# A change to a kernel

A Trainium2 kernel in raw Bass. Each change is traced through the code before it is run; then its result is given, and at the end why.

## The kernel

This version passes the check below. Parts that the changes do not touch are left out, as marked.

~~~python
from contextlib import ExitStack
import numpy as np
import concourse.bass as bass
from concourse import mybir
F32 = mybir.dt.float32
F32R = mybir.dt.float32r
I32 = mybir.dt.int32
U32 = mybir.dt.uint32
ALU = mybir.AluOpType
ACT = mybir.ActivationFunctionType
AX = mybir.AxisListType
P = 128
LN_EPS = 1e-5
GATE_EPS = 1e-6
class Count:
    def __init__(self, sem):
        self.sem, self.n = sem, 0
    def up(self, ins):
        self.n += 1
        ins.then_inc(self.sem, 1)
    def settle(self, eng, ins):
        self.up(ins)
        eng.wait_ge(self.sem, self.n)
def build_program(nc, x, Wq, bq, Wk, bk, Wv, bv, Wo, bo, layerscale, gate_w, expert_bias, w_up, w_down, out):
    B, S, D = x.shape
    E, I, _ = w_up.shape
    assert D == P and S % 512 == 0 and I == 512
    BT = S // P
    NT = B * BT
    HALVES = 2
    HT = NT // HALVES
# ... lines 32 to 39 stand in the diff
    LOG_S = float(np.log(np.float32(S)))
    K_SCALE = float(1.0 / np.sqrt(np.float32(D)))
    xs = [nc.dram_tensor(f"sorted_x{h}", [FT * P, D], F32, kind="Internal").ap() for h in range(HALVES)]
    ys = [nc.dram_tensor(f"sorted_y{h}", [FT * P, D], F32, kind="Internal").ap() for h in range(HALVES)]
    x_t = x.rearrange("b (t p) d -> p (b t) d", p=P)
    out_t = out.rearrange("b (t p) d -> p (b t) d", p=P)
    with ExitStack() as ctx:
        def sb(name, shape, dt=F32):
            return ctx.enter_context(nc.sbuf_tensor(name, shape, dt))
        def sem(name):
            return ctx.enter_context(nc.semaphore(name))
        X = sb("X", [P, NT, D])
        XN2 = sb("XN2", [P, NT, D])
        wup_hi = sb("wup_hi", [P, E * I], F32R)
        wup_lo = sb("wup_lo", [P, E * I], F32R)
        wdn = sb("wdn", [P, E * IC * 2 * D], F32R)
# ... lines 56 to 59 left out
        w_o = sb("w_o", [P, P])
        b_row = sb("b_row", [P, 6, P])
# ... lines 62 to 65 left out
        ident = sb("ident", [P, P])
        ones = sb("ones", [P, P])
        before = sb("before", [P, P])
        zeros = sb("zeros", [P, 2, D])
        neg_log_s = sb("neg_log_s", [P, 1])
        xn = sb("xn", [P, BT, D])
# ... lines 72 to 76 left out
        QK = sb("QK", [P, BT, 2, P])
        V = sb("V", [P, 2, BT, D])
        probs = sb("probs", [P, 2, S])
# ... lines 80 to 86 stand in the diff
        mv_n = sb("mv_n", [P, BT, 2])
        ss_qk = sb("ss_qk", [P, 2, BT])
        ss_p = sb("ss_p", [P, BT])
        r_x = sb("r_x", [P, BT])
# ... lines 91 to 96 stand in the diff
        thr = sb("thr", [P, HT])
        tix = sb("tix", [P, FT])
        m1 = sb("m1", [P, HT])
# ... lines 100 to 114 left out
        exf = sb("exf", [P, FT])
        exp_packed = sb("exp_packed", [P, FT])
        experts = sb("experts", [P, HALVES, FT], I32)
# ... lines 118 to 140 stand in the diff
        up_loaded = [sem(f"up_loaded{i}") for i in range(2)]
        dn_loaded = [sem(f"dn_loaded{i}") for i in range(2)]
        cleared = sem("cleared")
# ... lines 144 to 147 left out
        act_drained = sem("act_drained")
        dve_drained = sem("dve_drained")
        scores_done = sem("scores_done")
        probs_ready = sem("probs_ready")
        pv_done = sem("pv_done")
        oT_ready = sem("oT_ready")
# ... lines 154 to 164 left out
        xn2_ready = sem("xn2_ready")
        exp_in = sem("exp_in")
        exp_out = sem("exp_out")
# ... lines 168 to 174 stand in the diff
        up_done = sem("up_done")
        hid_ready = sem("hid_ready")
        hT_done = sem("hT_done")
        hhi_ready = sem("hhi_ready")
# ... lines 179 to 203 stand in the diff
        NJ = B * BT
        for J in range(NJ):
            b, j = divmod(J, BT)
# ... lines 207 to 212 left out
            if b > HB and (b - 1) % HB == 0 and j == 1:
                plan.append(("step", J, ("rt", (b - 1) // HB - 1, 0)))
# ... lines 215 to 223 stand in the diff
        number = {s: n for n, s in enumerate(steps)}
        act_at, dve_at, na, nd = {}, {}, 0, 0
# ... lines 226 to 235 left out
        def _(sp):
# ... lines 237 to 243 left out
            for b in range(1, B):
                sp.dma_start(X[:, b * BT:(b + 1) * BT, :], x_t[:, b * BT:(b + 1) * BT, :]).then_inc(x_loaded[b], 16)
            sp.wait_ge(consts, 4)
            for h in range(HALVES):
                sp.dma_start(xs[h].rearrange("(p r) d -> p r d", p=P), zeros[:, 0:1, :].to_broadcast([P, FT, D])).then_inc(cleared, 16)
            for e in range(E):
                if e >= 2:
# ... lines 251 to 281 stand in the diff
        def _(pool):
            own = Count(s_pool)
# ... lines 284 to 297 left out
            def rsqrt(dst, src, scale, n):
                own.settle(pool, pool.tensor_scalar(nv[:, 0:n], src, scale, LN_EPS, ALU.mult, ALU.add))
                own.settle(pool, pool.tensor_scalar(dst.bitcast(I32), nv[:, 0:n].bitcast(I32), -0.5, float(0x5f3759df), ALU.mult, ALU.add))
                own.settle(pool, pool.tensor_scalar(nh[:, 0:n], nv[:, 0:n], -0.5, None, ALU.mult))
                for _ in range(3):
                    own.settle(pool, pool.tensor_tensor(ntm[:, 0:n], dst, nh[:, 0:n], ALU.mult))
                    own.settle(pool, pool.tensor_tensor(ntm[:, 0:n], dst, ntm[:, 0:n], ALU.mult))
                    own.settle(pool, pool.tensor_scalar(ntm[:, 0:n], ntm[:, 0:n], 1.5, None, ALU.add))
                    own.settle(pool, pool.tensor_tensor(dst, dst, ntm[:, 0:n], ALU.mult))
# ... lines 307 to 322 left out
            def scatter(h, t_from, t_to):
                if t_from == 0:
                    if h == 0:
                        pool.wait_ge(cleared, 16 * HALVES)
                    pool.wait_ge(xn2_ready, (h + 1) * HB)
                    pool.wait_ge(routed, h + 1)
                for t in range(t_from, t_to):
                    for k in range(TOPK):
                        pool.indirect_dma_start(xs[h][:, :], bass.IndirectOffsetOnAxis(ap=slots[:, h, k, t:t + 1], axis=0),
                                                XN2[:, h * HT + t, :], None).then_inc(scattered[h], 16)
# ... lines 333 to 343 stand in the diff
                                                bass.IndirectOffsetOnAxis(ap=slots[:, h, k, g * BT % HT + t:g * BT % HT + t + 1], axis=0)
                                                ).then_inc(gathered[g], 16)
# ... lines 346 to 348 left out
            for b in range(B):
# ... lines 350 to 359 left out
                if b == B - 1:
                    scatter(0, 3, HT)
# ... lines 362 to 369 stand in the diff
            def act_step(s):
                kind, b, g = s
                W = bank(s)
# ... lines 373 to 386 left out
                elif kind == "wd":
                    act.activation(wdn_parts(b)[:, :, 0, :], W.rearrange("p (c h) -> p c h", h=D), ACT.Copy).then_inc(act_drained, 1)
# ... lines 389 to 391 left out
            def scale_q(b):
                act.wait_ge(rk_ready, b + 1)
# ... lines 394 to 399 stand in the diff
                if what == "scores":
                    b, j = divmod(J, BT)
                    if J == 0:
                        act.wait_ge(consts, 4)
                    act.wait_ge(scores_done, J + 1)
                    if J >= 2:
                        act.wait_ge(pv_done, J - 1)
                    act.activation(probs[:, J % 2, :], psS[:, J % 2, :], ACT.Sigmoid, bias=neg_log_s[:, 0:1],
                                   scale=K_SCALE).then_inc(probs_ready, 1)
                elif what == "pv":
                    if J % BT == BT - 1:
                        act.wait_ge(pv_done, J + 1)
# ... lines 412 to 458 stand in the diff
            def split3(dst, lhs, rhs, start=True, stop=True):
                pe.matmul(dst, lhs[0], rhs[0], start=True, stop=False)
                pe.matmul(dst, lhs[0], rhs[1], start=False, stop=False)
                return pe.matmul(dst, lhs[1], rhs[0], start=False, stop=True)
            def pe_step(s):
                kind, b, g = s
                W = bank(s)
                if number[s] >= 2:
                    last = steps[number[s] - 2]
# ... lines 468 to 535 left out
            def pv(J):
                b, j = divmod(J, BT)
                pe.wait_ge(probs_ready, J + 1)
                if j == 0 and b > 0:
                    pe.wait_ge(oT_ready, b)
                for g in range(QG):
# ... lines 542 to 613 stand in the diff
            def stats(dst_mv, src, base_t):
                for t in range(BT):
                    ins = dve.bn_stats(bst[:, t, :], src[:, base_t + t, :])
                own.settle(dve, ins)
                for t in range(BT):
                    ins = dve.bn_aggr(dst_mv[:, t, :], bst[:, t, :])
                return ins
# ... lines 621 to 641 left out
            def centre(dst, src, i, width=P):
                own.settle(dve, dve.tensor_reduce(wsum[:, i:i + 1], src, AX.X, ALU.add))
                own.settle(dve, dve.tensor_scalar(wsum[:, i:i + 1], wsum[:, i:i + 1], -1.0 / P, None, ALU.mult))
                ins = dve.tensor_scalar(dst, src, wsum[:, i:i + 1], None, ALU.add)
                return ins
            def dve_step(s):
                kind, b, g = s
                W = bank(s)
# ... lines 650 to 652 left out
                if "A" in READERS[kind]:
                    dve.wait_ge(act_drained, act_at[s])
                cols = slice(g * 512, (g + 1) * 512)
                if kind == "wa":
                    dve.wait_ge(row_loaded, 16 * 6)
# ... lines 658 to 667 stand in the diff
                    own.settle(dve, centre(b_row[:, 1, :], b_row[:, 1, :], 5))
                    dve.engine_nop().then_inc(weights_ready, 1)
                    return
                if kind == "gt":
                    dve.tensor_copy(gate_T[:, :], W[:, 0:E]).then_inc(dve_drained, 1)
                elif kind == "qkv":
                    if g == 0 and b > 0:
                        dve.wait_ge(step_done, number[("kT", b - 1, 1)] + 1)
                        dve.wait_ge(rk_ready, b)
                        if b >= 2:
                            dve.wait_ge(pv_done, BT * (b - 1))
                    dve.tensor_tensor(QK[:, g, :, :], W[:, 0:2 * P].rearrange("p (a d) -> p a d", a=2), b_row[:, 0:2, :], ALU.add)
# ... lines 680 to 688 stand in the diff
                                      ).then_inc(dve_drained, 1)
                elif kind == "kT":
                    dve.tensor_tensor(kT_lo[:, b % 2, cols], W, kT_hi[:, b % 2, cols].bitcast(F32), ALU.subtract
                                      ).then_inc(dve_drained, 1)
                elif kind == "wd":
                    dve.tensor_tensor(wdn_parts(b)[:, :, 1, :], W.rearrange("p (c h) -> p c h", h=D), wdn_parts(b)[:, :, 0, :].bitcast(F32),
                                      ALU.subtract).then_inc(dve_drained, 1)
                elif kind == "wu":
                    e = slice(b * I, (b + 1) * I)
                    dve.tensor_tensor(wup_lo[:, e], W, wup_hi[:, e].bitcast(F32), ALU.subtract).then_inc(dve_drained, 1)
                elif kind == "pj":
                    bias = b_row[:, 3:4, :].to_broadcast([P, GT, D])
                    ins = dve.tensor_tensor(proj[:, g * GT:(g + 1) * GT, :], W.rearrange("p (t d) -> p t d", d=D), bias, ALU.add)
# ... lines 702 to 710 stand in the diff
                    ins = dve.tensor_tensor(L[:, b * BT:(b + 1) * BT, :], W[:, 0:BT * E].rearrange("p (t e) -> p t e", e=E), bias, ALU.add)
                    ins.then_inc(dve_drained, 1)
                    dve.wait_ge(dve_drained, dve_at[s])
# ... lines 714 to 716 left out
            def residual(b):
                dve.wait_ge(rp_ready, b + 1)
                for t in range(BT):
                    T = b * BT + t
                    ins = dve.scalar_tensor_tensor(out=X[:, T, :], in0=proj[:, t, :], scalar=r_p[:, t:t + 1], in1=X[:, T, :],
# ... lines 722 to 753 left out
            def route_slots(h, W):
# ... lines 755 to 767 left out
                own.settle(dve, dve.tensor_tensor(ext[:, :, :], endt[:, :].unsqueeze(1).to_broadcast([P, FT, E]),
                                                  tix[:, :].unsqueeze(2).to_broadcast([P, FT, E]), ALU.is_le))
# ... lines 770 to 777 stand in the diff
                own.settle(dve, dve.tensor_tensor(ra[:, :, :], ra[:, :, :], incl[:, :, :].rearrange("p e t -> p t e"), ALU.add))
                own.settle(dve, dve.tensor_tensor(ra[:, :, :], ra[:, :, :], over_t(base[:, :]), ALU.add))
                for k in range(TOPK):
                    own.settle(dve, dve.tensor_tensor(rb[:, :, :], ra[:, :, :], oh[k][:, :, :], ALU.mult))
# ... lines 782 to 787 stand in the diff
                if s is not None and s[0] == "nT" and s[2] == 0:
                    norm_n(s[1])
# ... lines 790 to 800 left out
                        residual(s[1])
                if what == "scores" and J % BT == 3 and J // BT + 2 < B:
# ... lines 803 to 879 stand in the diff
    import numpy as _np
    import concourse.bacc as _bacc
# ... lines 882 to 885 left out
    for name in _INS:
        a = _np.ascontiguousarray(inputs[name])
        arrays[f"in_{name}_dram"] = a
        args.append(nc.dram_tensor(f"in_{name}_dram", a.shape, _mybir.dt.from_np(a.dtype), kind="ExternalInput").ap())
    shape = inputs['L0_attn_x'].shape
    args.append(nc.dram_tensor("out_0_dram", shape, _mybir.dt.float32, kind="ExternalOutput").ap())
# ... lines 892 to 894 left out
~~~

## The check

Each version is built for the chip and then run in the instruction-level simulator with its race detector on. The run must end, and the outputs must be finite and agree with the reference within bounds. A version can fail by a data race, a semaphore race, a deadlock, NaN or inf, wrong values, a read of memory that it has not written, or a refusal by the build. The simulator fills memory that was never written with NaN and refuses most reads of bytes that still belong to an earlier tile. The race detector takes semaphore waits and drains, with what follows from them, as order. Queue order serves between TensorE's matmuls and transposes, except in the row-tile case below; on another engine it does not order a compute instruction's write after an earlier compute instruction's read, whatever the distance. It also counts as data races, when nothing orders them, two engines on one PSUM bank and 32-partition quadrant, reads included; two matmuls from different row tiles of one tiling mode into one bank and quadrant; and two Pool instructions in which different Q7 cores both read or both write the same 16 partitions, the cores being counted from each operand's start partition. A wait on an engine's compute instruction covers its earlier compute instructions. Most reads of SBUF or PSUM bytes last written under another tensor's name are refused, padding included.

## Change 1, to the kernel above

~~~diff
--- before.py
+++ after.py
@@ -32,8 +32,12 @@
     HB = B // HALVES
     TOPK = 2
     FT = (HT * P * TOPK + E * (P - 1)) // P
-    LOOPS = (FT - 4) // 2
-    AHEAD = 6
+    STEPS = FT + 3
+    PEEL = (13, 5)
+    UNROLL = 4
+    FINAL_FROM = 17
+    LOOPS = [(FT - 6 - PEEL[0]) // UNROLL, (FINAL_FROM - PEEL[1]) // UNROLL]
+    PACK = UNROLL + 3
     IC = I // P
     QG = S // 512
     GT = 512 // P
@@ -80,7 +84,7 @@
         oT = sb("oT", [P, S])
         proj = sb("proj", [P, BT, D])
         xn2T = xnT
-        scrap = sb("scrap", [P, P])
+        scrap = sb("scrap", [P, GT, P])
         L = sb("L", [P, NT, E])
         bst = sb("bst", [P, BT, 6])
         mv_x = sb("mv_x", [P, BT, 2])
@@ -91,6 +95,8 @@
         r_qk = sb("r_qk", [P, 2, BT])
         r_p = sb("r_p", [P, BT])
         r_n = sb("r_n", [P, BT])
+        mv_f = sb("mv_f", [P, BT, 2])
+        r_f = sb("r_f", [P, 2, BT])
         nv, nh, ntm = (sb(n, [P, 2 * BT]) for n in ("newton_v", "newton_h", "newton_t"))
         desc = sb("desc", [P, E])
         seg = sb("seg", [P, E * HT])
@@ -118,23 +124,23 @@
         gates = sb("gates", [P, HALVES, TOPK, HT])
         slots_f = sb("slots_f", [P, HT])
         slots = sb("slots", [P, HALVES, TOPK, HT], U32)
-        xin = sb("xin", [P, 2, D])
+        xin = sb("xin", [P, 4, D])
         xT_hi = sb("xT_hi", [P, 2, P], F32R)
         xT_lo = sb("xT_lo", [P, 2, P], F32R)
         hid = probs[:, 0, :].rearrange("p (a i) -> p a i", a=2)
         hT_hi = kT_hi[:, 0, :].rearrange("p (a i) -> p a i", a=2)
         hT_lo = kT_lo[:, 0, :].rearrange("p (a i) -> p a i", a=2)
-        yo = sb("yo", [P, 2, D])
+        yo = sb("yo", [P, 4, D])
         G = [QK, V[:, :, :, :].rearrange("p a t d -> p (a t d)").rearrange("p (t k d) -> p t k d", k=TOPK, d=D)]
         fo = proj
-        fz = oT[:, :].rearrange("p (t d) -> p t d", d=D)
+        fz = [oT[:, :].rearrange("p (t d) -> p t d", d=D), xn[:, :, :]]
         psS = ctx.enter_context(nc.psum_tensor("psS", [P, 2, S], F32))
         psO = ctx.enter_context(nc.psum_tensor("psO", [P, S], F32))
         psW = ctx.enter_context(nc.psum_tensor("psW", [P, 2, 512], F32))
         psU = psS[:, 0, :].rearrange("p (a n) -> p a n", a=2)
         psH = psS[:, 1, :].rearrange("p (a n) -> p a n", a=2)
-        psX = psO[:, :].rearrange("p (a n) -> p a n", a=2)
-        psY = psW
+        psX = psO[:, 0:P]
+        psY = psO[:, 512:512 + 2 * D]
         x_loaded = [sem(f"x_loaded{b}") for b in range(B)]
         w_loaded = sem("w_loaded")
         row_loaded = sem("row_loaded")
@@ -168,7 +174,7 @@
         chosen_ready = sem("chosen_ready")
         routed = sem("routed")
         scattered = [sem(f"scattered{h}") for h in range(HALVES)]
-        xin_loaded = [sem(f"xin_loaded{i}") for i in range(2)]
+        xin_loaded = [sem(f"xin_loaded{i}") for i in range(4)]
         xT_done = sem("xT_done")
         xhi_ready = sem("xhi_ready")
         xlo_ready = sem("xlo_ready")
@@ -179,25 +185,27 @@
         hlo_ready = sem("hlo_ready")
         down_done = sem("down_done")
         yo_ready = sem("yo_ready")
-        y_stored = [sem(f"y_stored{i}") for i in range(2)]
+        y_stored = [sem(f"y_stored{i}") for i in range(4)]
         gathered = [sem(f"gathered{g}") for g in range(NT // BT)]
         mixed0 = sem("mixed0")
-        f_in = sem("f_in")
-        f_norm = sem("f_norm")
-        g_free = sem("g_free")
+        mixed = sem("mixed")
+        f_stats = sem("f_stats")
+        rf_ready = sem("rf_ready")
+        f_scaled = sem("f_scaled")
+        f_added = sem("f_added")
         final_ready = sem("final_ready")
         stored = [sem(f"stored{g}") for g in range(NT // BT)]
         s_dve, s_act, s_pool = sem("dve_own"), sem("act_own"), sem("pool_own")
         def front(b):
-            return {0: [("xT", b, 0), ("xT", b, 1)],
-                    1: [("qkv", b, 0), ("qkv", b, 1)], 2: [("qkv", b, 2), ("qkv", b, 3)],
-                    3: [("qkv", b, 4), ("qkv", b, 5)], 4: [("qkv", b, 6), ("qkv", b, 7)],
-                    6: [("qT", b, 0), ("kT", b, 0)], 7: [("qT", b, 1), ("kT", b, 1)]}
+            return {0: [("xT", b, 0), ("xT", b, 1)], 1: [("qkv", b, t) for t in range(0, 3)],
+                    2: [("qkv", b, t) for t in range(3, 6)], 3: [("qkv", b, t) for t in range(6, BT)],
+                    5: [("qT", b, 0), ("kT", b, 0)], 6: [("qT", b, 1), ("kT", b, 1)]}
         def back(b):
-            return {2: [("pj", b, 0), ("pj", b, 1)], 5: [("nT", b, 0), ("nT", b, 1)], 6: [("lg", b, 0)]}
+            return {1: [("pj", b, 0)], 2: [("pj", b, 1)], 5: [("nT", b, 0)], 6: [("nT", b, 1)], 7: [("lg", b, 0)]}
         def weights_of(J):
-            e, odd = J // 4, J % 4
-            return [("wu", e, 0)] if odd == 1 else [("wd", e, 0)] if odd == 3 else []
+            b, j = divmod(J, BT)
+            n = {0: 0, 3: 1, 4: 2, 7: 3}.get(j)
+            return [] if n is None else [("wu" if n % 2 == 0 else "wd", 2 * b + n // 2, 0)]
         plan = [("setup", -1, s) for s in (("wa", 0, 0), ("gt", 0, 0))]
         for s in range(8):
             plan += [("step", -1, st) for st in front(0).get(s, [])]
@@ -215,9 +223,20 @@
             if J > 0:
                 plan.append(("pv", J - 1, None))
         plan.append(("pv", NJ - 1, None))
-        for s in range(8):
-            plan += [("step", NJ, st) for st in back(B - 1).get(s, [])]
-        plan.append(("step", NJ, ("rt", HALVES - 1, 0)))
+        beside = {1: [("pj", B - 1, 0)], 2: [("pj", B - 1, 1)], 8: [("nT", B - 1, 0)], 9: [("nT", B - 1, 1)],
+                  10: [("lg", B - 1, 0)], 12: [("rt", HALVES - 1, 0)]}
+        for i in range(PEEL[0]):
+            plan.append(("expert", i, None))
+            plan += [("step", NJ, st) for st in beside.get(i, [])]
+        def pieces(g):
+            return {0: ("mix", g, 0), 1: ("mix", g, 1), 2: ("stat", g, 0), 3: ("stat", g, 1), 5: ("norm", g, 0), 6: ("norm", g, 1),
+                    7: ("stat2", g, 0), 8: ("stat2", g, 1), 10: ("norm2", g, 0), 11: ("norm2", g, 1)}
+        GROUPS = NT // BT
+        final_beside = {}
+        for g in range(GROUPS // 2):
+            for n, piece in pieces(g).items():
+                final_beside.setdefault(FINAL_FROM + 12 * g + n, []).append(piece)
+        final_after = [piece for g in range(GROUPS // 2, GROUPS) for piece in pieces(g).values()]
         READERS = {"wa": "V", "gt": "V", "xT": "A", "qkv": "V", "qT": "AV", "kT": "AV", "pj": "V",
                    "nT": "A", "lg": "V", "wu": "AV", "wd": "AV", "rt": "V"}
         steps = [s for _, _, s in plan if s is not None]
@@ -251,31 +270,39 @@
                     sp.wait_ge(step_done, number[("wd", e - 2, 0)] + 1)
                 sp.dma_start(stage_up[:, e % 2, :, :], w_up[e].rearrange("(c p) h -> p c h", p=P)).then_inc(up_loaded[e % 2], 16)
                 sp.dma_start(stage_dn[:, e % 2, :], w_down[e]).then_inc(dn_loaded[e % 2], 16)
+            def store_final(g):
+                sp.wait_ge(final_ready, g + 1)
+                sp.dma_start(out_t[:, g * BT:(g + 1) * BT, :], fz[g % 2]).then_inc(stored[g], 16)
             for h in range(HALVES):
                 t0 = h * FT
                 sp.wait_ge(scattered[h], 16 * HT * TOPK)
-                for i in range(AHEAD):
-                    if t0 + i >= 2:
-                        sp.wait_ge(xT_done, t0 + i - 1)
-                    sp.dma_start(xin[:, (t0 + i) % 2, :], xs[h][i * P:(i + 1) * P, :]).then_inc(xin_loaded[(t0 + i) % 2], 16)
-                PAIRS = (FT - AHEAD) // 2
-                with sp.Fori(0, PAIRS) as k:
-                    for u in range(2):
-                        sp.wait_ge(yo_ready, k * 2 + (t0 + u + 1))
-                        sp.dma_start(ys[h][bass.ds(k * (2 * P) + u * P, P), :], yo[:, (t0 + u) % 2, :]).then_inc(y_stored[(t0 + u) % 2], 16)
-                        sp.wait_ge(xT_done, k * 2 + (t0 + u + AHEAD - 1))
-                        sp.dma_start(xin[:, (t0 + u + AHEAD) % 2, :], xs[h][bass.ds(k * (2 * P) + (u + AHEAD) * P, P), :]
-                                     ).then_inc(xin_loaded[(t0 + u + AHEAD) % 2], 16)
-                for i in range(2 * PAIRS, FT):
-                    sp.wait_ge(yo_ready, t0 + i + 1)
-                    sp.dma_start(ys[h][i * P:(i + 1) * P, :], yo[:, (t0 + i) % 2, :]).then_inc(y_stored[(t0 + i) % 2], 16)
-                    if i + AHEAD < FT:
-                        sp.wait_ge(xT_done, t0 + i + AHEAD - 1)
-                        sp.dma_start(xin[:, (t0 + i + AHEAD) % 2, :], xs[h][(i + AHEAD) * P:(i + AHEAD + 1) * P, :]
-                                     ).then_inc(xin_loaded[(t0 + i + AHEAD) % 2], 16)
-            for g in range(NT // BT):
-                sp.wait_ge(final_ready, g + 1)
-                sp.dma_start(out_t[:, g * BT:(g + 1) * BT, :], fz[:, :, :] if g % 2 == 0 else xn[:, :, :]).then_inc(stored[g], 16)
+                def load(i, k=0):
+                    t = t0 + i
+                    if i >= UNROLL or h > 0:
+                        sp.wait_ge(xT_done, UNROLL * k + t - UNROLL + 1)
+                    sp.dma_start(xin[:, t % 4, :], xs[h][bass.ds(UNROLL * P * k + i * P, P), :]).then_inc(xin_loaded[t % 4], 16)
+                def step(i, k=0):
+                    if i - 3 >= 0:
+                        sp.wait_ge(yo_ready, UNROLL * k + t0 + i - 2)
+                        sp.dma_start(ys[h][bass.ds(UNROLL * P * k + (i - 3) * P, P), :], yo[:, (t0 + i - 3) % 4, :]
+                                     ).then_inc(y_stored[(t0 + i - 3) % 4], 16)
+                    if i + 6 < FT:
+                        load(i + 6, k)
+                    if h == 1:
+                        for kind, g, half in final_beside.get(i - 2, []):
+                            if kind == "norm2" and half == 1:
+                                store_final(g)
+                for i in range(6):
+                    load(i)
+                for i in range(PEEL[h]):
+                    step(i)
+                with sp.Fori(0, LOOPS[h]) as k:
+                    for u in range(UNROLL):
+                        step(PEEL[h] + u, k)
+                for i in range(PEEL[h] + UNROLL * LOOPS[h], STEPS):
+                    step(i)
+            for g in range(GROUPS // 2, GROUPS):
+                store_final(g)
             for g in range(NT // BT):
                 sp.wait_ge(stored[g], 16)
         @block.gpsimd
@@ -333,11 +360,10 @@
             def gather(g):
                 h = g * BT // HT
                 if g * BT % HT == 0:
-                    last = (h + 1) * FT
-                    pool.wait_ge(y_stored[0], 16 * ((last + 1) // 2))
-                    pool.wait_ge(y_stored[1], 16 * (last // 2))
+                    for r in range(4):
+                        pool.wait_ge(y_stored[r], 16 * len([t for t in range((h + 1) * FT) if t % 4 == r]))
                 if g >= 2:
-                    pool.wait_ge(g_free, g - 1)
+                    pool.wait_ge(mixed, 2 * (g - 1))
                 for t in range(BT):
                     for k in range(TOPK):
                         pool.indirect_dma_start(G[g % 2][:, t, k, :], None, ys[h][:, :],
@@ -362,8 +388,22 @@
             norm_p(B - 1)
             norm_n(B - 1)
             scatter(1, 0, HT)
-            for g in range(NT // BT):
-                gather(g)
+            def final_std(g, n):
+                pool.wait_ge(f_stats, 2 * g + n + 1)
+                rsqrt(r_f[:, 0, :], mv_f[:, :, 1], 1.0, BT)
+                own.settle(pool, pool.tensor_tensor(r_f[:, 1, :], mv_f[:, :, 0], r_f[:, 0, :], ALU.mult))
+                own.settle(pool, pool.tensor_scalar(r_f[:, 1, :], r_f[:, 1, :], -1.0, None, ALU.mult))
+                pool.engine_nop().then_inc(rf_ready, 1)
+            gather(0)
+            gather(1)
+            for g in range(GROUPS // 2):
+                final_std(g, 0)
+                final_std(g, 1)
+            gather(2)
+            gather(3)
+            for g in range(GROUPS // 2, GROUPS):
+                final_std(g, 0)
+                final_std(g, 1)
         @block.scalar
         def _(act):
             own = Count(s_act)
@@ -394,6 +434,42 @@
                 for t in range(BT):
                     ins = act.activation(QK[:, t, 0, :], QK[:, t, 0, :], ACT.Copy, scale=r_qk[:, 0, t:t + 1])
                 ins.then_inc(qs_ready, 1)
+            def expert_step(h, i, k=0):
+                t, k4 = h * FT + i, UNROLL * k
+                if 0 <= i < FT:
+                    act.wait_ge(up_done, k4 + t + 1)
+                    act.activation(hid[:, t % 2, :], psU[:, t % 2, :], ACT.Gelu).then_inc(hid_ready, 1)
+                if i + 2 < FT:
+                    act.wait_ge(xT_done, k4 + t + 3)
+                    act.activation(xT_hi[:, t % 2, :], psX, ACT.Copy).then_inc(xhi_ready, 1)
+                if 0 <= i - 1 < FT:
+                    act.wait_ge(hT_done, k4 + t)
+                    act.activation(hT_hi[:, (t - 1) % 2, :], psH[:, (t - 1) % 2, :], ACT.Copy).then_inc(hhi_ready, 1)
+            def first_tiles(h):
+                for i in range(-2, 0):
+                    expert_step(h, i)
+            def final_piece(kind, g, half):
+                h = g * BT // HT
+                tiles = range(half * BT // 2, (half + 1) * BT // 2)
+                if kind == "mix":
+                    if half == 0:
+                        act.wait_ge(gathered[g], 16 * BT * TOPK)
+                        if g > 0:
+                            act.wait_ge(f_scaled, 4 * (g - 1) + 2)
+                    for t in tiles:
+                        T = g * BT % HT + t
+                        ins = act.activation(fo[:, t, :], G[g % 2][:, t, 0, :], ACT.Copy, scale=gates[:, h, 0, T:T + 1])
+                    ins.then_inc(mixed0, 1)
+                elif kind in ("norm", "norm2"):
+                    n = int(kind == "norm2")
+                    if half == 0:
+                        act.wait_ge(rf_ready, 2 * g + n + 1)
+                        if n == 0 and g >= 2:
+                            act.wait_ge(stored[g - 2], 16)
+                    for t in tiles:
+                        src = fz[g % 2][:, t, :] if n else fo[:, t, :]
+                        ins = act.activation(fz[g % 2][:, t, :], src, ACT.Identity, bias=r_f[:, 1, t:t + 1], scale=r_f[:, 0, t:t + 1])
+                    ins.then_inc(f_scaled, 1)
             for what, J, s in plan:
                 if s is not None and s[0] == "qT" and s[2] == 0:
                     scale_q(s[1])
@@ -412,47 +488,28 @@
                         if J // BT > 0:
                             act.wait_ge(step_done, number[("pj", J // BT - 1, 1)] + 1)
                         act.activation(oT[:, :], psO[:, :], ACT.Copy).then_inc(oT_ready, 1)
+                elif what == "expert":
+                    if J == 0:
+                        first_tiles(0)
+                    expert_step(0, J)
                 elif s[0] == "rt":
                     route_exp(s[1])
                 else:
                     act_step(s)
-            def gelu(par, wait):
-                act.wait_ge(up_done, wait)
-                act.activation(hid[:, par, :], psU[:, par, :], ACT.Gelu).then_inc(hid_ready, 1)
-            def split_hi(par, wait):
-                act.wait_ge(xT_done, wait)
-                act.activation(xT_hi[:, par, :], psX[:, par, 0:P], ACT.Copy).then_inc(xhi_ready, 1)
-            def split_h(par, wait):
-                act.wait_ge(hT_done, wait)
-                act.activation(hT_hi[:, par, :], psH[:, par, :], ACT.Copy).then_inc(hhi_ready, 1)
             for h in range(HALVES):
-                t0 = h * FT
-                split_hi(t0 % 2, t0 + 1)
-                split_hi((t0 + 1) % 2, t0 + 2)
-                gelu(t0 % 2, t0 + 1)
-                split_hi(t0 % 2, t0 + 3)
-                gelu((t0 + 1) % 2, t0 + 2)
-                split_hi((t0 + 1) % 2, t0 + 4)
-                split_h(t0 % 2, t0 + 1)
-                with act.Fori(0, LOOPS) as k:
-                    for u in range(2):
-                        gelu((t0 + u) % 2, k * 2 + (t0 + u + 3))
-                        split_hi((t0 + u) % 2, k * 2 + (t0 + u + 5))
-                        split_h((t0 + u + 1) % 2, k * 2 + (t0 + u + 2))
-                for i in range(2 + 2 * LOOPS, FT + 1):
-                    if i < FT:
-                        gelu((t0 + i) % 2, t0 + i + 1)
-                    if i + 2 < FT:
-                        split_hi((t0 + i) % 2, t0 + i + 3)
-                    split_h((t0 + i - 1) % 2, t0 + i)
-            for g in range(NT // BT):
-                h = g * BT // HT
-                act.wait_ge(gathered[g], 16 * BT * TOPK)
-                if g > 0:
-                    act.wait_ge(f_in, 2 * g - 1)
-                for t in range(BT):
-                    ins = act.activation(fo[:, t, :], G[g % 2][:, t, 0, :], ACT.Copy, scale=gates[:, h, 0, g * BT % HT + t:g * BT % HT + t + 1])
-                ins.then_inc(mixed0, 1)
+                if h > 0:
+                    first_tiles(h)
+                    for i in range(PEEL[h]):
+                        expert_step(h, i)
+                with act.Fori(0, LOOPS[h]) as k:
+                    for u in range(UNROLL):
+                        expert_step(h, PEEL[h] + u, k)
+                for i in range(PEEL[h] + UNROLL * LOOPS[h], STEPS):
+                    expert_step(h, i)
+                    for piece in final_beside.get(i, []) if h == 1 else []:
+                        final_piece(*piece)
+            for piece in final_after:
+                final_piece(*piece)
         @block.tensor
         def _(pe):
             pe.wait_ge(consts, 5)
@@ -542,72 +599,83 @@
                     cols = slice(g * 512, (g + 1) * 512)
                     ins = pe.matmul(psO[:, cols], V[:, b % 2, j, :], probs[:, J % 2, cols], start=(j == 0), stop=(j == BT - 1))
                 ins.then_inc(pv_done, 1)
+            def turn_x(t, k, loads):
+                pe.wait_ge(xin_loaded[t % 4], 16 * k + loads)
+                if t > 0:
+                    pe.wait_ge(xlo_ready, UNROLL * k + t)
+                pe.transpose(psX, xin[:, t % 4, :], ident[:, :]).then_inc(xT_done, 1)
+            def up(t, k, off):
+                pe.wait_ge(xlo_ready, UNROLL * k + t + 1)
+                dst, w = psU[:, t % 2, :], bass.ds(off, I)
+                pe.matmul(dst, xT_hi[:, t % 2, :], wup_hi[:, w], start=True, stop=False)
+                pe.matmul(dst, xT_hi[:, t % 2, :], wup_lo[:, w], start=False, stop=False)
+                pe.matmul(dst, xT_lo[:, t % 2, :], wup_hi[:, w], start=False, stop=True).then_inc(up_done, 1)
+            def turn_h(t, k):
+                pe.wait_ge(hid_ready, UNROLL * k + t + 1)
+                for c in range(IC):
+                    ins = pe.transpose(psH[:, t % 2, c * P:(c + 1) * P], hid[:, t % 2, c * P:(c + 1) * P], ident[:, :])
+                ins.then_inc(hT_done, 1)
+            def down(t, k, off):
+                pe.wait_ge(hlo_ready, UNROLL * k + t + 1)
+                if t > 0:
+                    pe.wait_ge(yo_ready, UNROLL * k + t)
+                for c in range(IC):
+                    w = wdn[:, bass.ds(off * 2 + c * 2 * D, 2 * D)]
+                    pe.matmul(psY, hT_hi[:, t % 2, c * P:(c + 1) * P], w, start=(c == 0), stop=False)
+                    ins = pe.matmul(psY, hT_lo[:, t % 2, c * P:(c + 1) * P], w, start=False, stop=(c == IC - 1))
+                ins.then_inc(down_done, 1)
+            def expert_step(h, i, k, offs):
+                t = h * FT + i
+                if 0 <= i < FT:
+                    up(t, k, offs[1])
+                if i + 2 < FT:
+                    turn_x(t + 2, k, 16 * ((t + 2) // 4 + 1))
+                if 0 <= i - 3:
+                    down(t - 3, k, offs[0])
+                if 0 <= i - 1 < FT:
+                    turn_h(t - 1, k)
+            def offsets(h, i, n):
+                packed = pe.value_load(experts[0:1, h, bass.ds(i, 1)], min_val=0, max_val=E ** PACK - 1)
+                return [pe.snap(((packed >> (3 * u)) & (E - 1)) * I) for u in range(n)]
+            def peeled(h, i, known={}):
+                first = i - i % UNROLL
+                at = min(max(first - 3, 0), FT - 1)
+                if known.get("at") != (h, at):
+                    known["at"], known["offs"] = (h, at), offsets(h, at, min(PACK, FT - at))
+                o = known["offs"]
+                expert_step(h, i, 0, (o[i - 3 - at] if i >= 3 else None, o[i - at] if 0 <= i < FT else None))
+            def first_tiles(h):
+                pe.wait_ge(routed, h + 1)
+                if h == 0:
+                    pe.wait_ge(oT_ready, B)
+                    pe.wait_ge(probs_ready, NJ)
+                    pe.wait_ge(act_drained, act_at[("wd", E - 1, 0)])
+                    pe.wait_ge(dve_drained, dve_at[("wd", E - 1, 0)])
+                for i in range(-2, 0):
+                    expert_step(h, i, 0, None)
             for what, J, s in plan:
                 if what == "scores":
                     scores(J)
                 elif what == "pv":
                     pv(J)
+                elif what == "expert":
+                    if J == 0:
+                        first_tiles(0)
+                    peeled(0, J)
                 else:
                     pe_step(s)
-            def turn_x(par, xin_wait):
-                pe.wait_ge(xin_loaded[par], xin_wait)
-                pe.transpose(psX[:, par, 0:P], xin[:, par, :], ident[:, :]).then_inc(xT_done, 1)
-            def up(par, t1, off):
-                pe.wait_ge(xlo_ready, t1)
-                dst = psU[:, par, :]
-                pe.matmul(dst, xT_hi[:, par, :], wup_hi[:, bass.ds(off, I)], start=True, stop=False)
-                pe.matmul(dst, xT_hi[:, par, :], wup_lo[:, bass.ds(off, I)], start=False, stop=False)
-                pe.matmul(dst, xT_lo[:, par, :], wup_hi[:, bass.ds(off, I)], start=False, stop=True).then_inc(up_done, 1)
-            def turn_h(par, t1):
-                pe.wait_ge(hid_ready, t1)
-                for c in range(IC):
-                    ins = pe.transpose(psH[:, par, c * P:(c + 1) * P], hid[:, par, c * P:(c + 1) * P], ident[:, :])
-                ins.then_inc(hT_done, 1)
-            def down(par, t1, off):
-                pe.wait_ge(hlo_ready, t1)
-                for c in range(IC):
-                    w = wdn[:, bass.ds(off * 2 + c * 2 * D, 2 * D)]
-                    pe.matmul(psY[:, par, 0:2 * D], hT_hi[:, par, c * P:(c + 1) * P], w, start=(c == 0), stop=False)
-                    ins = pe.matmul(psY[:, par, 0:2 * D], hT_lo[:, par, c * P:(c + 1) * P], w, start=False, stop=(c == IC - 1))
-                ins.then_inc(down_done, 1)
             for h in range(HALVES):
-                t0 = h * FT
-                def offsets(i, n):
-                    packed = pe.value_load(experts[0:1, h, bass.ds(i, 1)], min_val=0, max_val=16 ** 4 - 1)
-                    return [pe.snap(((packed >> (4 * u)) & (E - 1)) * I) for u in range(n)]
-                pe.wait_ge(routed, h + 1)
-                if h == 0:
-                    pe.wait_ge(act_drained, act_at[steps[-1]])
-                    pe.wait_ge(dve_drained, dve_at[steps[-1]])
-                    pe.wait_ge(oT_ready, B)
-                    pe.wait_ge(probs_ready, NJ)
-                def fill(i):
-                    return 16 * ((t0 + i) // 2 + 1)
-                offs = offsets(0, 2)
-                turn_x(t0 % 2, fill(0))
-                turn_x((t0 + 1) % 2, fill(1))
-                up(t0 % 2, t0 + 1, offs[0])
-                turn_x(t0 % 2, fill(2))
-                up((t0 + 1) % 2, t0 + 2, offs[1])
-                turn_x((t0 + 1) % 2, fill(3))
-                turn_h(t0 % 2, t0 + 1)
-                with pe.Fori(0, LOOPS) as k:
-                    offs = offsets(k * 2, 4)
-                    for u in range(2):
-                        up((t0 + u) % 2, k * 2 + (t0 + u + 3), offs[u + 2])
-                        turn_x((t0 + u) % 2, k * 16 + fill(u + 4))
-                        down((t0 + u) % 2, k * 2 + (t0 + u + 1), offs[u])
-                        turn_h((t0 + u + 1) % 2, k * 2 + (t0 + u + 2))
-                last = 2 * LOOPS
-                offs = offsets(last, 4) + (offsets(FT - 1, 1) if FT - last > 4 else [])
-                for i in range(2 + last, FT + 2):
-                    if i < FT:
-                        up((t0 + i) % 2, t0 + i + 1, offs[i - last])
-                    if i + 2 < FT:
-                        turn_x((t0 + i) % 2, fill(i + 2))
-                    down((t0 + i - 2) % 2, t0 + i - 1, offs[i - 2 - last])
-                    if i - 1 < FT:
-                        turn_h((t0 + i - 1) % 2, t0 + i)
+                if h > 0:
+                    first_tiles(h)
+                    for i in range(PEEL[h]):
+                        peeled(h, i)
+                n = PEEL[h]
+                with pe.Fori(0, LOOPS[h]) as k:
+                    offs = offsets(h, k * UNROLL + (n - 3), PACK)
+                    for u in range(UNROLL):
+                        expert_step(h, n + u, k, (offs[u], offs[u + 3]))
+                for i in range(n + UNROLL * LOOPS[h], STEPS):
+                    peeled(h, i)
         @block.vector
         def _(dve):
             own = Count(s_dve)
@@ -658,10 +726,10 @@
                     own.settle(dve, centre(w_qkv[:, 0:P], W[:, 0:P], 0))
                     own.settle(dve, centre(w_qkv[:, P:2 * P], W[:, P:2 * P], 1))
                     own.settle(dve, dve.tensor_copy(w_qkv[:, 2 * P:3 * P], W[:, 2 * P:3 * P]))
-                    ins = dve.tensor_tensor(scrap[:, :], W[:, 3 * P:4 * P], b_row[:, 4, :], ALU.mult)
+                    ins = dve.tensor_tensor(scrap[:, 0, :], W[:, 3 * P:4 * P], b_row[:, 4, :], ALU.mult)
                     ins.then_inc(dve_drained, 1)
                     dve.wait_ge(dve_drained, dve_at[s])
-                    own.settle(dve, centre(w_o[:, :], scrap[:, :], 2))
+                    own.settle(dve, centre(w_o[:, :], scrap[:, 0, :], 2))
                     own.settle(dve, centre(b_row[:, 0, :], b_row[:, 0, :], 3))
                     own.settle(dve, dve.tensor_tensor(b_row[:, 3, :], b_row[:, 3, :], b_row[:, 4, :], ALU.mult))
                     own.settle(dve, centre(b_row[:, 3, :], b_row[:, 3, :], 4))
@@ -680,9 +748,11 @@
                     dve.tensor_tensor(V[:, b % 2, g, :], W[:, 2 * P:3 * P], b_row[:, 2, :], ALU.add).then_inc(dve_drained, 1)
                     dve.wait_ge(dve_drained, dve_at[s])
                     for a in range(2):
-                        own.settle(dve, dve.tensor_tensor_reduce(out=scrap[:, :], in0=QK[:, g, a, :], in1=QK[:, g, a, :], scale=1.0, scalar=0.0,
-                                                                 op0=ALU.mult, op1=ALU.add, accum_out=ss_qk[:, a, g:g + 1]))
+                        ins = dve.tensor_tensor_reduce(out=scrap[:, a, :], in0=QK[:, g, a, :], in1=QK[:, g, a, :], scale=1.0, scalar=0.0,
+                                                       op0=ALU.mult, op1=ALU.add, accum_out=ss_qk[:, a, g:g + 1])
+                    own.up(ins)
                     if g == BT - 1:
+                        dve.wait_ge(own.sem, own.n)
                         dve.engine_nop().then_inc(qk_stats, 1)
                 elif kind == "qT":
                     dve.tensor_tensor(qT_lo[:, b % 2, cols], W, qT_hi[:, b % 2, cols].bitcast(F32), ALU.subtract
@@ -702,9 +772,10 @@
                     ins.then_inc(dve_drained, 1)
                     dve.wait_ge(dve_drained, dve_at[s])
                     for t in range(g * GT, (g + 1) * GT):
-                        own.settle(dve, dve.tensor_tensor_reduce(out=scrap[:, :], in0=proj[:, t, :], in1=proj[:, t, :], scale=1.0, scalar=0.0,
+                        own.up(dve.tensor_tensor_reduce(out=scrap[:, t % GT, :], in0=proj[:, t, :], in1=proj[:, t, :], scale=1.0, scalar=0.0,
                                                        op0=ALU.mult, op1=ALU.add, accum_out=ss_p[:, t:t + 1]))
                     if g == QG - 1:
+                        dve.wait_ge(own.sem, own.n)
                         dve.engine_nop().then_inc(p_stats, 1)
                 elif kind == "lg":
                     bias = eb_row[:, :].unsqueeze(1).to_broadcast([P, BT, E])
@@ -770,8 +841,8 @@
                 own.settle(dve, dve.tensor_reduce(exf[:, :], ext[:, :, :], AX.X, ALU.add))
                 own.settle(dve, dve.tensor_scalar(exf[:, :], exf[:, :], float(E - 1), None, ALU.min))
                 own.settle(dve, dve.tensor_copy(exp_packed[:, :], exf[:, :]))
-                for u in range(1, 4):
-                    own.settle(dve, dve.scalar_tensor_tensor(out=exp_packed[:, 0:FT - u], in0=exf[:, u:FT], scalar=float(16 ** u),
+                for u in range(1, PACK):
+                    own.settle(dve, dve.scalar_tensor_tensor(out=exp_packed[:, 0:FT - u], in0=exf[:, u:FT], scalar=float(E ** u),
                                                              in1=exp_packed[:, 0:FT - u], op0=ALU.mult, op1=ALU.add))
                 own.settle(dve, dve.tensor_copy(experts[:, h, :], exp_packed[:, :]))
                 own.settle(dve, dve.tensor_tensor(incl[:, :, :], incl[:, :, :], tot[:, :, :], ALU.subtract))
@@ -782,6 +853,58 @@
                     own.settle(dve, dve.tensor_reduce(slots_f[:, :], rb[:, :, :], AX.X, ALU.add))
                     own.settle(dve, dve.tensor_copy(slots[:, h, k, :], slots_f[:, :]))
                 dve.engine_nop().then_inc(routed, 1)
+            def expert_step(h, i, k=0):
+                t, k4 = h * FT + i, UNROLL * k
+                if i + 2 < FT:
+                    dve.wait_ge(xhi_ready, k4 + t + 3)
+                    dve.tensor_tensor(xT_lo[:, t % 2, :], psX, xT_hi[:, t % 2, :].bitcast(F32), ALU.subtract).then_inc(xlo_ready, 1)
+                if 0 <= i - 3:
+                    dve.wait_ge(down_done, k4 + t - 2)
+                    if t - 3 >= 4:
+                        dve.wait_ge(y_stored[(t - 3) % 4], 16 * k + 16 * ((t - 3) // 4))
+                    dve.tensor_reduce(yo[:, (t - 3) % 4, :], psY.rearrange("p (a d) -> p d a", a=2), AX.X, ALU.add).then_inc(yo_ready, 1)
+                if 0 <= i - 1 < FT:
+                    par = (t - 1) % 2
+                    dve.wait_ge(hhi_ready, k4 + t)
+                    dve.tensor_tensor(hT_lo[:, par, :], psH[:, par, :], hT_hi[:, par, :].bitcast(F32), ALU.subtract).then_inc(hlo_ready, 1)
+            def first_tiles(h):
+                for i in range(-2, 0):
+                    expert_step(h, i)
+            def final_piece(kind, g, half):
+                h = g * BT // HT
+                T0 = g * BT
+                tiles = range(half * BT // 2, (half + 1) * BT // 2)
+                half_tiles = slice(half * BT // 2, (half + 1) * BT // 2)
+                fin = fz[g % 2]
+                if kind == "mix":
+                    dve.wait_ge(mixed0, 2 * g + half + 1)
+                    for t in tiles:
+                        T = T0 % HT + t
+                        ins = dve.scalar_tensor_tensor(out=fo[:, t, :], in0=G[g % 2][:, t, 1, :], scalar=gates[:, h, 1, T:T + 1],
+                                                       in1=fo[:, t, :], op0=ALU.mult, op1=ALU.add)
+                    ins.then_inc(mixed, 1)
+                elif kind in ("stat", "stat2"):
+                    n = int(kind == "stat2")
+                    src = fin if n else fo
+                    if n:
+                        dve.wait_ge(f_scaled, 4 * g + half + 1)
+                        dve.tensor_tensor(fin[:, half_tiles, :], fin[:, half_tiles, :], XN2[:, T0 + tiles[0]:T0 + tiles[-1] + 1, :],
+                                          ALU.add).then_inc(f_added, 1)
+                        dve.wait_ge(f_added, 2 * g + half + 1)
+                    else:
+                        dve.wait_ge(mixed, 2 * g + half + 1)
+                    for t in tiles:
+                        ins = dve.bn_stats(bst[:, t, :], src[:, t, :])
+                    own.settle(dve, ins)
+                    for t in tiles:
+                        ins = dve.bn_aggr(mv_f[:, t, :], bst[:, t, :])
+                    own.up(ins)
+                    if half == 1:
+                        dve.wait_ge(own.sem, own.n)
+                        dve.engine_nop().then_inc(f_stats, 1)
+                elif kind == "norm2" and half == 1:
+                    dve.wait_ge(f_scaled, 4 * g + 4)
+                    dve.tensor_tensor(fin, fin, X[:, T0:T0 + BT, :], ALU.add).then_inc(final_ready, 1)
             stats_x(0)
             norm_x(0)
             for what, J, s in plan:
@@ -803,77 +926,24 @@
                     stats_x(J // BT + 2)
                 if what == "scores" and J % BT == 7 and J // BT + 2 < B:
                     norm_x(J // BT + 2)
-            def split_lo(par, wait):
-                dve.wait_ge(xhi_ready, wait)
-                dve.tensor_tensor(xT_lo[:, par, :], psX[:, par, 0:P], xT_hi[:, par, :].bitcast(F32), ALU.subtract
-                                  ).then_inc(xlo_ready, 1)
-            def split_h(par, wait):
-                dve.wait_ge(hhi_ready, wait)
-                dve.tensor_tensor(hT_lo[:, par, :], psH[:, par, :], hT_hi[:, par, :].bitcast(F32), ALU.subtract
-                                  ).then_inc(hlo_ready, 1)
-            def take_y(par, wait, stored_before):
-                dve.wait_ge(down_done, wait)
-                if stored_before is not None:
-                    dve.wait_ge(y_stored[par], stored_before)
-                dve.tensor_reduce(yo[:, par, :], psY[:, par, 0:2 * D].rearrange("p (a d) -> p d a", a=2), AX.X, ALU.add
-                                  ).then_inc(yo_ready, 1)
+                if what == "expert":
+                    if J == 0:
+                        first_tiles(0)
+                    expert_step(0, J)
             for h in range(HALVES):
-                t0 = h * FT
-                split_lo(t0 % 2, t0 + 1)
-                split_lo((t0 + 1) % 2, t0 + 2)
-                split_lo(t0 % 2, t0 + 3)
-                split_lo((t0 + 1) % 2, t0 + 4)
-                split_h(t0 % 2, t0 + 1)
-                first = 2 if h == 0 else 0
-                for i in range(2, 2 + first):
-                    split_lo((t0 + i) % 2, t0 + i + 3)
-                    take_y((t0 + i) % 2, t0 + i - 1, None)
-                    split_h((t0 + i - 1) % 2, t0 + i)
-                with dve.Fori(first // 2, LOOPS) as k:
-                    for u in range(2):
-                        split_lo((t0 + u) % 2, k * 2 + (t0 + u + 5))
-                        take_y((t0 + u) % 2, k * 2 + (t0 + u + 1), k * 16 + 16 * ((t0 + u) // 2))
-                        split_h((t0 + u + 1) % 2, k * 2 + (t0 + u + 2))
-                for i in range(2 + 2 * LOOPS, FT + 2):
-                    if i + 2 < FT:
-                        split_lo((t0 + i) % 2, t0 + i + 3)
-                    take_y((t0 + i) % 2, t0 + i - 1, 16 * ((t0 + i - 2) // 2))
-                    if i - 1 < FT:
-                        split_h((t0 + i - 1) % 2, t0 + i)
-            def rsqrt(dst, src, n):
-                own.settle(dve, dve.tensor_scalar(nv[:, 0:n], src, 1.0, LN_EPS, ALU.mult, ALU.add))
-                own.up(dve.tensor_scalar(dst.bitcast(I32), nv[:, 0:n].bitcast(I32), -0.5, float(0x5f3759df), ALU.mult, ALU.add))
-                own.settle(dve, dve.tensor_scalar(nh[:, 0:n], nv[:, 0:n], -0.5, None, ALU.mult))
-                for _ in range(3):
-                    own.settle(dve, dve.tensor_tensor(ntm[:, 0:n], dst, nh[:, 0:n], ALU.mult))
-                    own.settle(dve, dve.tensor_tensor(ntm[:, 0:n], dst, ntm[:, 0:n], ALU.mult))
-                    own.settle(dve, dve.scalar_tensor_tensor(out=dst, in0=ntm[:, 0:n], scalar=1.5, in1=dst, op0=ALU.add, op1=ALU.mult))
-            for g in range(NT // BT):
-                h = g * BT // HT
-                T0 = g * BT
-                fin = fz if g % 2 == 0 else xn
-                dve.wait_ge(mixed0, g + 1)
-                for t in range(BT):
-                    ins = dve.scalar_tensor_tensor(out=fo[:, t, :], in0=G[g % 2][:, t, 1, :], scalar=gates[:, h, 1, T0 % HT + t:T0 % HT + t + 1],
-                                                   in1=fo[:, t, :], op0=ALU.mult, op1=ALU.add)
-                ins.then_inc(g_free, 1)
-                dve.wait_ge(g_free, g + 1)
-                own.settle(dve, stats(mv_n, fo, 0))
-                rsqrt(r_n[:, :], mv_n[:, :, 1], BT)
-                if g >= 2:
-                    dve.wait_ge(stored[g - 2], 16)
-                for t in range(BT):
-                    ins = dve.tensor_scalar(fin[:, t, :], fo[:, t, :], mv_n[:, t, 0:1], r_n[:, t:t + 1], ALU.subtract, ALU.mult)
-                ins.then_inc(f_in, 1)
-                dve.wait_ge(f_in, 2 * g + 1)
-                own.settle(dve, dve.tensor_tensor(fin[:, :, :], fin[:, :, :], XN2[:, T0:T0 + BT, :], ALU.add))
-                own.settle(dve, stats(mv_n, fin, 0))
-                rsqrt(r_n[:, :], mv_n[:, :, 1], BT)
-                for t in range(BT):
-                    ins = dve.tensor_scalar(fin[:, t, :], fin[:, t, :], mv_n[:, t, 0:1], r_n[:, t:t + 1], ALU.subtract, ALU.mult)
-                ins.then_inc(f_in, 1)
-                dve.wait_ge(f_in, 2 * g + 2)
-                dve.tensor_tensor(fin[:, :, :], fin[:, :, :], X[:, T0:T0 + BT, :], ALU.add).then_inc(final_ready, 1)
+                if h > 0:
+                    first_tiles(h)
+                    for i in range(PEEL[h]):
+                        expert_step(h, i)
+                with dve.Fori(0, LOOPS[h]) as k:
+                    for u in range(UNROLL):
+                        expert_step(h, PEEL[h] + u, k)
+                for i in range(PEEL[h] + UNROLL * LOOPS[h], STEPS):
+                    expert_step(h, i)
+                    for piece in final_beside.get(i, []) if h == 1 else []:
+                        final_piece(*piece)
+            for piece in final_after:
+                final_piece(*piece)
 _INS = ['L0_attn_x', 'L0_attn_Wq', 'L0_attn_bq', 'L0_attn_Wk', 'L0_attn_bk', 'L0_attn_Wv', 'L0_attn_bv', 'L0_attn_Wo',
         'L0_attn_bo', 'L0_attn_layerscale', 'L0_ffn_gate_w', 'L0_ffn_expert_bias', 'L0_ffn_w_up', 'L0_ffn_w_down']
 def kernel(**inputs):
~~~

### Trace

1. The hunks, in diff order.
   - Constants: `STEPS = FT + 3`, `PEEL`, `UNROLL`, `FINAL_FROM = 17`, two loop counts, `PACK = 7`.
   - SBUF: `scrap` gets 4 slots, `xin` and `yo` get 4 slots each, and `mv_f` and `r_f` are new. `fz` becomes a pair (`oT`, `xn`).
   - PSUM: `psX` is the first bank of `psO` and `psY` the second; `psW` is left to the steps.
   - Semaphores: 4 each of `xin_loaded` and `y_stored`; new `mixed`, `f_stats`, `rf_ready`, `f_scaled`, `f_added`.
   - Plan: step placement changes, 13 expert steps of half 0 enter the plan, and `pieces`, `final_beside` and `final_after` appear.
   - SP: `load`, `step`, `store_final`.
   - Pool: `y_stored` waits over 4 classes, `final_std`.
   - ACT, PE, DVE: `expert_step`, peeled steps, final pieces; DVE packing by `E ** u`; two statistics blocks with fewer settles.

2. Numbers. PSUM holds 4096 fp32 per partition. `psS` 2S, `psO` S and `psW` 1024 fit at S = 1024, so BT = 8. The `weights_of` formula reaches 2·3+1 = 7 with b up to 3, and the shift of 3 goes with E = 8. `gather(3)` gives GROUPS = 4, so B = 4, NT = 32, HT = 16. FT = (4096 + 1016)//128 = 39 and STEPS = 42. `LOOPS` = [(39-6-13)//4, 12//4] = [5, 3]. Half 0 runs 0..12, 13..32, 33..41; half 1 runs 0..4, 5..16, 17..41.

3. Loads into `xin`. Is a slot overwritten before its transpose? Tile t waits `xT_done` ≥ t-3, which covers tile t-4, the slot's previous user. Tile 4 waits 1, tile 20 waits 17, and tile 39 (half 1, i = 0) waits 36. The PE wait is 16·(t//4+1): tile 0 gives 16, tile 39 gives 160. The previous load of a class has landed before the next is issued, so one semaphore never has two DMAs in flight. Closed.

4. PSUM banks. Is single-buffered `psX` safe? `turn_x(t)` waits `xlo_ready` ≥ t. DVE's subtraction waits `xhi_ready` for the same tile, so ACT's read and DVE's read are ordered and both finish before the next write. `down(t)` waits `yo_ready` ≥ t for `psY`. `up(t)` reuses the bank of tile t-2; `turn_h(t-2)`, one step earlier, waited `hid_ready` ≥ t-1. `turn_h(t-1)` follows `down(t-3)`, which waited `hlo_ready` ≥ t-2. At the start, `oT_ready` ≥ B and `probs_ready` ≥ NJ release `psO` and `psS`. The Trainium skill's rule of guarding by bank is met.

5. Stores from `yo`. Tile t waits `y_stored[t % 4]` ≥ 16·(t//4). Tile 4 waits 16 and tile 38 waits 144, which is its 9 predecessors in class 2. Pool's half-0 waits are 10, 10, 10 and 9 tiles. These agree.

6. Expert offsets. Seven base-8 digits stay below 2^21, exact in VectorE's fp32 (the Trainium skill on VectorE puts the limit at 2^24). In the loop of half 0, k = 4 reads index 26 and offsets 26..32; its last step i = 32 uses expert 32 for `up` and 29 for `down`. In the tail, i = 38 has `at` = 33, n = 6, index 5; i = 41 has `at` = 37, n = 2, index 1. All in range.

7. `scrap` without settles. Can a second step overwrite a slot too early? Each `qkv` or `pj` step first executes `dve.wait_ge(dve_drained, dve_at[s])` on an instruction issued after the earlier reductions, and that wait covers them. Closed.

8. Final pieces, data. `mixed0` reaches 2g+half+1 before DVE mixes. `stat` waits `mixed`, Pool waits `f_stats` ≥ 2g+1, and ACT's `norm` waits `rf_ready` ≥ 2g+1. `stat2` waits `f_scaled` ≥ 4g+half+1 before adding `XN2`, and Pool rewrites `r_f` only after `f_stats` ≥ 2g+2, which follows both `norm` halves. ACT's mix of g+1 comes after `norm2` of g, so DVE's next `mv_f` write is ordered after Pool's read. `gather(2)` waits `mixed` ≥ 2. No race appears here.

9. Who stores each group? `store_final(g)` is called by SP in two places. One is inside `step(i)` in half 1, over `final_beside.get(i - 2, [])` when `kind == "norm2" and half == 1`. The other is after all steps, for `range(GROUPS // 2, GROUPS)`, which is g = 2 and 3. The keys are `FINAL_FROM + 12 * g + n` with n = 11 for that piece: g = 0 gives 28, g = 1 gives 40.
   - g = 0: SP looks up 28 at i = 30, inside the tail 17..41, and the store is issued.
   - g = 1: SP would look up 40 at i = 42. The tail is `range(PEEL[h] + UNROLL * LOOPS[h], STEPS)` = range(17, 42), ending at i = 41, which looks up 39. Key 39 holds only ("norm2", 1, 0), whose half is 0.
   The Fori steps have i = 5..8 at build time, lookups 3..6, all empty. So `store_final(1)` is never emitted.

10. Does ACT or DVE lose that piece too? They use `final_beside.get(i)` without the shift, and i = 40 is in their range. `final_ready` therefore does reach 2; only the DMA and its increment of `stored[1]` are absent.

11. Who waits on `stored[1]`? ACT's `norm` for g = 3, half 0 executes `act.wait_ge(stored[g - 2], 16)`, which is `stored[1]` ≥ 16. The only increment of `stored[g]` in the changed SP code is in `store_final(g)`, so the value stays 0. ACT stops there. DVE then stops in `stat2` of g = 3 at `f_scaled` ≥ 13, Pool in `final_std(3, 1)` at `f_stats` ≥ 8, and SP in `store_final(3)` at `final_ready` ≥ 4. Even without ACT's wait, SP's closing `sp.wait_ge(stored[g], 16)` for g = 1 would never pass.

12. Could something stop the run sooner? SP at i = 30 waits `final_ready` ≥ 1. DVE reaches that at its own step 28, which needs input tiles up to 30. SP has by then issued loads through i = 29+6 = 35, and the `yo` stores through tile 26. Tile 25's `yo`, formed at DVE step 28, needs only tile 21's class store, so there is no cycle. Groups 0, 1 and 2 proceed. SBUF growth is a few KiB and the total cannot be formed from the printed lines.

13. Forecast: races and PSUM order close in steps 3 to 8. The missing store of group 1 is certain on every schedule, because the lookup shift of 2 passes the last step by one. It leaves ACT and SP waiting forever on `stored[1]`, so a deadlock is expected.

Verdict before the run: it deadlocks (chance of passing: 3 in 100).

### Result

The version deadlocked.

~~~text
DeadlockException: Deadlock detected!
simulate(): machine quiescent with 41 timeline(s) still parked — deadlock:
  core 0 I-1656: parked on SemWait { wait: SyncWait { sync_type: semaphore, id: 163, ant_name: Some("f_stats"), wait_mode: sem_ge_imm, wait_value: Some(8), wait_reg: None }, receive_overhead_ns: 35 }
  core 0 I-2401: parked on SemWait { wait: SyncWait { sync_type: semaphore, id: 169, ant_name: Some("stored1"), wait_mode: sem_ge_imm, wait_value: Some(16), wait_reg: None }, receive_overhead_ns: 8 }
[cut]
~~~

## Trying a fix

Step 9 found the fault. The message's `f_stats` wait for 8 is Pool's `final_std(3, 1)`, and its `stored1` wait for 16 lacks the DMA of `store_final(1)`. Looking up `i - 1` reaches key 40 at `i = 41`, SP's last step, and key 28 at 29.

~~~diff
--- before.py
+++ after.py
@@ -290,5 +290,5 @@
                         load(i + 6, k)
                     if h == 1:
-                        for kind, g, half in final_beside.get(i - 2, []):
+                        for kind, g, half in final_beside.get(i - 1, []):
                             if kind == "norm2" and half == 1:
                                 store_final(g)
~~~

Both early stores are now emitted once, so `stored[1]` reaches 16. The risk is SP waiting sooner for `final_ready`. At steps 29 and 41 SP first waits for the `yo` of tiles 26 and 38, which DVE forms after its pieces of steps 28 and 40, so no new cycle arises. Only group 3's last pieces have never run, and they repeat group 1's pattern. A race or wrong values hidden behind the deadlock remain possible. Chance of passing: 87 in 100.

The patched version passed the check.

The pass confirms the missing store as the fault and shows no second one in the simulator; the patched version was not run on a chip. The patch cures the fault and keeps the whole change; it gives up one SP step of slack before each early store. By the code, keeping the shift of 2 and calling `store_final(1)` after the steps, before `store_final(2)`, would also do. "Only group 3's last pieces have never run" is false: the store of group 1 and SP's closing wait on it had not run either.

## Why change 1 failed

The rule comes from the code: a wait needs an increment that some engine issues, and here the increment hangs on a DMA that a table lookup must reach while the program is built.

The earlier kernel stored every group in one plain `for g in range(NT // BT)` loop, so no store could fall between two ranges. A chip would hang too, because the instruction is absent from the program (not run).

The trace in hindsight. Step 9 decided it, with step 11 carrying the missing store to the parked waits.

Step 12 is false in one place. It says SP at i = 30 has issued "loads through i = 29+6 = 35, and the `yo` stores through tile 26". `step` puts its store and `load(i + 6, k)` before `store_final`, so at that wait the loads reach 36 and the stores reach tile 27. Its conclusion of no cycle there stands. In the patched version the wait moves to i = 29, where 35 and 26 are the right numbers.

Step 13 is false where it leaves "ACT and SP waiting forever on `stored[1]`". Only ACT waits there. SP is stopped earlier in its program, in `store_final(3)` at `final_ready` ≥ 4, as step 11 says, and never reaches its closing wait on `stored[1]`. The forecast of a deadlock stands.

Step 2 inferred S, B and E from lengths and constants, since the shapes are not printed. The two parked waits fit those numbers, and so does the pass of the patched version, whose lookup reaches the last key at the last step. That pass supports the closures in steps 3 to 8 in the simulator only.

To carry over. When work is hung on step numbers through a table and one engine reads the table with a shift, check that every key the engine must act on, plus the shift, is a step that this engine looks up while the program is built. An entry that falls outside must be issued in another place, or the shift must change.
